# Expert output scatter: marking the empty slot rows, redirecting them to valid token rows, and dropping the `bounds_check` argument for the later slots

A Trainium2 kernel in raw Bass, reviewed for correctness before it was run.

## The reference

~~~python
import numpy as np
import jax
import jax.numpy as jnp
def _softmax(x, axis=-1):
    return jax.nn.softmax(x, axis=axis)
def _gelu(x):
    return jax.nn.gelu(x, approximate=True)
def _silu(x):
    return jax.nn.silu(x)
def _sigmoid(x):
    return jax.nn.sigmoid(x)
def _layernorm(x, axis=-1, eps=1e-05):
    m = jnp.mean(x, axis=axis, keepdims=True)
    v = jnp.var(x, axis=axis, keepdims=True)
    return (x - m) / jnp.sqrt(v + eps)
def _scatter_add(tgt, idx, src, axis=0):
    return tgt.at[idx].add(src)
def _segment_sum(src, seg, n):
    return jax.ops.segment_sum(src, seg, n)
kernel_name = 'mk_prb_d1_jaxref_r8_52eec8'
def setup_inputs(seed: int=0):
    np.random.seed(seed)
    _w = jnp.asarray
    def _L0_attn_setup():
        import jax, jax.numpy as jnp
        import numpy as np
        D = 128
        H = 16
        DK = D // H
        CHUNK = 64
        EPS = 1e-05
        def _layernorm_noaffine(k):
            mu = jnp.mean(k, axis=-1, keepdims=True)
            var = jnp.mean((k - mu) ** 2, axis=-1, keepdims=True)
            return (k - mu) / jnp.sqrt(var + EPS)
        def _linear_attn(x, W_qkv, W_o):
            B, L, Dm = x.shape
            qkv = (x @ W_qkv).reshape(B, L, 3, H, DK)
            q, k, v = (qkv[:, :, 0], qkv[:, :, 1], qkv[:, :, 2])
            k = _layernorm_noaffine(k)
            nC = L // CHUNK
            to_chunks = lambda t: t.reshape(B, nC, CHUNK, H, DK).transpose(1, 0, 2, 3, 4)
            qc, kc, vc = (to_chunks(q), to_chunks(k), to_chunks(v))
            causal = jnp.tril(jnp.ones((CHUNK, CHUNK), dtype=bool))
            def step(S, chunk):
                q_c, k_c, v_c = chunk
                inter = jnp.einsum('bhde,bthe->bthd', S, q_c)
                scores = jnp.einsum('bthd,bshd->bhts', q_c, k_c)
                scores = jnp.where(causal, scores, 0.0)
                intra = jnp.einsum('bhts,bshd->bthd', scores, v_c)
                S = S + jnp.einsum('bthd,bthe->bhde', v_c, k_c)
                return (S, inter + intra)
            S0 = jnp.zeros((B, H, DK, DK), dtype=x.dtype)
            _, ys = jax.lax.scan(step, S0, (qc, kc, vc))
            y = ys.transpose(1, 0, 2, 3, 4).reshape(B, L, Dm)
            return y @ W_o
        key = jax.random.key(seed)
        k1, k2, k3 = jax.random.split(key, 3)
        x = jax.random.normal(k1, (4, 512, D), dtype=jnp.float32)
        W_qkv = jax.random.normal(k2, (D, 3 * D), dtype=jnp.float32) * 0.02
        W_o = jax.random.normal(k3, (D, D), dtype=jnp.float32) * 0.02
        return {'x': x, 'W_qkv': W_qkv, 'W_o': W_o}
    _L0_attn_in = _L0_attn_setup()
    def _L0_ffn_setup():
        import jax, jax.numpy as jnp
        import numpy as np
        E, D, F = (8, 128, 512)
        LN_EPS = 1e-05
        key = jax.random.key(seed)
        k = jax.random.split(key, 8)
        x = jax.random.normal(k[0], (4, 256, D), jnp.float32)
        centroids = jax.random.normal(k[1], (E, D), jnp.float32) * 0.1
        ln_g = jnp.ones((E, D), jnp.float32)
        ln_b = jnp.zeros((E, D), jnp.float32)
        w1 = jax.random.normal(k[2], (E, F, D), jnp.float32) * (1.0 / np.sqrt(D))
        b1 = jnp.zeros((E, F), jnp.float32)
        w2 = jax.random.normal(k[3], (E, D, F), jnp.float32) * (1.0 / np.sqrt(F))
        b2 = jnp.zeros((E, D), jnp.float32)
        return {'input_features': x, 'centroids': centroids, 'ln_g': ln_g, 'ln_b': ln_b, 'w1': w1, 'b1': b1, 'w2': w2, 'b2': b2}
    _L0_ffn_in = _L0_ffn_setup()
    _d = {'L0_attn_x': _L0_attn_in['x'], 'L0_attn_W_qkv': _L0_attn_in['W_qkv'], 'L0_attn_W_o': _L0_attn_in['W_o'], 'L0_ffn_centroids': _L0_ffn_in['centroids'], 'L0_ffn_ln_g': _L0_ffn_in['ln_g'], 'L0_ffn_ln_b': _L0_ffn_in['ln_b'], 'L0_ffn_w1': _L0_ffn_in['w1'], 'L0_ffn_b1': _L0_ffn_in['b1'], 'L0_ffn_w2': _L0_ffn_in['w2'], 'L0_ffn_b2': _L0_ffn_in['b2']}
    _x0 = _d['L0_attn_x']
    _d['L0_attn_x'] = jax.random.normal(jax.random.fold_in(jax.random.key(seed), 1), (8, 1024, 128), dtype=_x0.dtype)
    del _x0
    return _d
def reference(L0_attn_x, L0_attn_W_qkv, L0_attn_W_o, L0_ffn_centroids, L0_ffn_ln_g, L0_ffn_ln_b, L0_ffn_w1, L0_ffn_b1, L0_ffn_w2, L0_ffn_b2):
    def _L0_attn_ref(x, W_qkv, W_o):
        import jax, jax.numpy as jnp
        import numpy as np
        D = 128
        H = 16
        DK = D // H
        CHUNK = 64
        EPS = 1e-05
        def _layernorm_noaffine(k):
            mu = jnp.mean(k, axis=-1, keepdims=True)
            var = jnp.mean((k - mu) ** 2, axis=-1, keepdims=True)
            return (k - mu) / jnp.sqrt(var + EPS)
        def _linear_attn(x, W_qkv, W_o):
            B, L, Dm = x.shape
            qkv = (x @ W_qkv).reshape(B, L, 3, H, DK)
            q, k, v = (qkv[:, :, 0], qkv[:, :, 1], qkv[:, :, 2])
            k = _layernorm_noaffine(k)
            nC = L // CHUNK
            to_chunks = lambda t: t.reshape(B, nC, CHUNK, H, DK).transpose(1, 0, 2, 3, 4)
            qc, kc, vc = (to_chunks(q), to_chunks(k), to_chunks(v))
            causal = jnp.tril(jnp.ones((CHUNK, CHUNK), dtype=bool))
            def step(S, chunk):
                q_c, k_c, v_c = chunk
                inter = jnp.einsum('bhde,bthe->bthd', S, q_c)
                scores = jnp.einsum('bthd,bshd->bhts', q_c, k_c)
                scores = jnp.where(causal, scores, 0.0)
                intra = jnp.einsum('bhts,bshd->bthd', scores, v_c)
                S = S + jnp.einsum('bthd,bthe->bhde', v_c, k_c)
                return (S, inter + intra)
            S0 = jnp.zeros((B, H, DK, DK), dtype=x.dtype)
            _, ys = jax.lax.scan(step, S0, (qc, kc, vc))
            y = ys.transpose(1, 0, 2, 3, 4).reshape(B, L, Dm)
            return y @ W_o
        return _linear_attn(x, W_qkv, W_o)
    def _L0_ffn_ref(input_features, centroids, ln_g, ln_b, w1, b1, w2, b2):
        import jax, jax.numpy as jnp
        import numpy as np
        E, D, F = (8, 128, 512)
        LN_EPS = 1e-05
        x = input_features.reshape(-1, D)
        aff = jax.lax.stop_gradient(x) @ centroids.T
        assign = jnp.argmax(aff, axis=1)
        onehot = jax.nn.one_hot(assign, E, dtype=x.dtype)
        mu = jnp.mean(x, axis=-1, keepdims=True)
        var = jnp.mean((x - mu) ** 2, axis=-1, keepdims=True)
        xhat = (x - mu) * jax.lax.rsqrt(var + LN_EPS)
        xn = xhat[None, :, :] * ln_g[:, None, :] + ln_b[:, None, :]
        h = jax.nn.relu(jnp.einsum('etd,efd->etf', xn, w1) + b1[:, None, :])
        y = x[None, :, :] + jnp.einsum('etf,edf->etd', h, w2) + b2[:, None, :]
        alpha = jax.nn.sigmoid(x @ centroids.T)
        a = alpha.T[:, :, None]
        gated = a * y + (1.0 - a) * x[None, :, :]
        out = jnp.einsum('te,etd->td', onehot, gated)
        return out.reshape(input_features.shape)
    x = L0_attn_x
    xn = _layernorm(x, axis=-1)
    x = x + _L0_attn_ref(xn, L0_attn_W_qkv, L0_attn_W_o) + _L0_ffn_ref(xn, L0_ffn_centroids, L0_ffn_ln_g, L0_ffn_ln_b, L0_ffn_w1, L0_ffn_b1, L0_ffn_w2, L0_ffn_b2)
    return x
_drawn_inputs = setup_inputs
def setup_inputs(seed=0):
    import zlib
    import numpy as np
    out = dict(_drawn_inputs(seed))
    spreads = {'L0_ffn_ln_g': (1.0, 0.2),
     'L0_ffn_ln_b': (0.0, 0.364),
     'L0_ffn_b1': (0.0, 0.375),
     'L0_ffn_b2': (0.0, 0.271)}
    factors = {}
    for name, (base, spread) in spreads.items():
        noise = np.random.default_rng([zlib.crc32(name.encode()), seed]).standard_normal(out[name].shape)
        drawn = base * np.exp(spread * noise) if base else spread * noise
        out[name] = jnp.asarray(drawn.astype(out[name].dtype))
    for name, factor in factors.items():
        out[name] = (out[name] * factor).astype(out[name].dtype)
    return out
~~~

## The kernel before

This version passed the check below.

Parts that the change does not touch are left out, as marked.

~~~python
import concourse.bass as bass
from concourse import mybir
from contextlib import ExitStack
F32, BF16 = mybir.dt.float32, mybir.dt.bfloat16
I32, U32 = mybir.dt.int32, mybir.dt.uint32
ALU = mybir.AluOpType
ACT = mybir.ActivationFunctionType
AX = mybir.AxisListType.X
def reach(eng, sem, value):
    if value > 0:
        eng.wait_ge(sem, value)
def moe_attention_kernel(nc, x, w_qkv, w_o, centroids, ln_g, ln_b, w1, b1, w2, b2, out):
    B, L, D = x.shape
    E, F, _ = w1.shape
    P = 128
    H = 16
    DK = D // H
    NCH = L // P
    NT = B * NCH
    NTOK = B * L
    HALF = B // 2
    NQ = NT // HALF
    G = 4
    J = H // G
    FC = F // P
    NS = NT + E - 1
    ROW = D + 4
    RING = 8
    ROUNDS = (NS + RING - 1) // RING
    DEEP = 16
    EPS = 1e-5
    BATCH = G * HALF
    NB = NT // BATCH
    CH = 64
    NC = P // CH
    PAIRS = J // 2
    LATE = 9
    RT = 72
    assert RT >= NTOK // P + 1
    PAIR = 2
    NH = NT // PAIR
    ROUTED = LATE * HALF // PAIR
    STEPS = [(0, 0, B // 2), (0, B // 2, B)] + [(c, 0, B) for c in range(1, NCH)]
    RAW = 3
    x_v = x.rearrange("b (c p) d -> p c b d", p=P)
    slots_d = nc.dram_tensor("slots_d", ((E * RT + 1) * P, ROW), F32, kind="Internal").ap()
    out_v = out.rearrange("b (c p) d -> p c b d", p=P)
    slots_v = slots_d.rearrange("(k p) r -> p k r", p=P)
    out_rows = out.rearrange("b l d -> (b l) d")
    ctx = ExitStack()
    with ctx:
        def sb(name, shape, dt=F32):
            return ctx.enter_context(nc.sbuf_tensor(name, shape, dt))
        def sem(name):
            return ctx.enter_context(nc.semaphore(name))
        S = {}
        def s(name):
            if name not in S:
                S[name] = sem(name)
            return S[name]
        def bcast(v, axis, n):
            shape = list(v.shape)
            return v.unsqueeze(axis).to_broadcast(shape[:axis] + [n] + shape[axis:])
        WE = F + FC * D
        CW = B * D
# ... lines 66 to 70 left out
        WSC = 2 + (3 * WE + CW - 1) // CW
        assert E * D <= CW and WSC <= NCH - 1
        rows = sb("rows", [P, NT, ROW])
        xT = sb("xT", [P, NT, P])
# ... lines 75 to 84 left out
        NSM = E * FC + 3 * E
# ... lines 86 to 104 left out
        TW = NC * PAIRS * CH
        pr = sb("pr", [P, 2, G, PAIR * TW])
        y = sb("y", [P, 2, HALF * P])
        SW = J * DK
        GW = 64
# ... lines 110 to 125 left out
        notbefore = sb("notbefore", [P, P], BF16)
        onesb = sb("onesb", [P, P], BF16)
        desc = sb("desc", [P, E])
        iot_i = sb("iot_i", [P, NS], I32)
        iotk = sb("iotk", [P, NS])
        cnt = sb("cnt", [P, 2, E])
        cnt_i = sb("cnt_i", [P, E], I32)
        before = sb("before", [P, E, E])
        ahead = sb("ahead", [P, E, E])
        base = sb("base", [P, E], BF16)
        tail0_i = sb("tail0_i", [P, E], I32)
        tail_i = sb("tail_i", [P, E], I32)
        fold = sb("fold", [P, FC])
        id_i = sb("id_i", [P, NT], I32)
        tmp_nt = sb("tmp_nt", [P, NT])
        tmp_nt2 = sb("tmp_nt2", [P, NT])
        top = sb("top", [P, NT])
        pos_i = sb("pos_i", [P, NT], I32)
        eid_i = sb("eid_i", [P, NS + RING], I32)
        place = sb("place", [P, NS + 1])
        place_i = sb("place_i", [P, NS + 1], I32)
        xs = rows[:, 0:DEEP, :]
        empty = sb("empty", [P, ROW])
        xss = wide[:, 0:2 * D].rearrange("p (a d) -> p a d", a=2)
        xsT = wide[:, 2 * D:4 * D].rearrange("p (a d) -> p a d", a=2)
        assert NS * E >= 4 * D
        room = qx[:, :, :, :, :].rearrange("p a i j t -> p (a i j t)")
        ht = room[:, 0:2 * F].rearrange("p (a f) -> p a f", a=2)
        ye = room[:, 2 * F:2 * F + DEEP * D].rearrange("p (k d) -> p k d", d=D)
        yb = room[:, 2 * F + DEEP * D:2 * F + DEEP * D + 2 * D].rearrange("p (a d) -> p a d", a=2)
        BANK = 512
        sc = ctx.enter_context(nc.psum_tensor("sc", [P, G * BANK], F32))
        SC = [sc[:, g * BANK:(g + 1) * BANK] for g in range(G)]
        banks = [ctx.enter_context(nc.psum_tensor(f"bank{i}", [P, BANK], F32)) for i in range(4)]
        FA, FB, Y = banks[0], banks[1], banks[2:4]
        RANK = HALF * GW
        def own_columns(up, par, c):
            v = vz[CH * up:CH * (up + 1), par, c, 0, 0, 0, 2 * DK * up:2 * DK * up + DK]
            return bass.AP(tensor=vz, offset=v.offset,
                           ap=[[2 * NC * HALF * G * PAIRS * SW, CH], [PAIRS * SW, HALF * G], [SW + DK, PAIRS], [1, DK]])
        def values_of(up, c):
            return vp[CH * c:CH * (c + 1), :].rearrange("p (q j d) -> p q j d", j=J, d=DK)[:, :, 2 * up:2 * up + 2, :]
        def by_act(h):
            return 1 if h < ROUTED else 0
        def inner(k):
            return SC[2 + k % 2] if k else FA
        def out_early(n):
            return n % 2 == 1 and n < 9
        block = ctx.enter_context(nc.Block())
        def expert_registers(eng):
            return [eng.alloc_register(f"expert{j}") for j in range(RING + 4)]
        def load_experts(eng, regs, i):
            eng.load(regs, eid_i[0:1, RING * i:RING * i + RING + 4])
            return [eng.snap(r, min_val=0, max_val=E - 1) for r in regs]
        @block.sync
        def _(sp):
            def load_tokens(c):
                sp.dma_start(xin[:, c, :, :], x_v[:, c, :, :]).then_inc(s(f"x_in{c + 1}"), 16)
            def load_w1(e):
                reach(sp, s("w1_ps"), e - RAW + 1)
                reach(sp, s("b1_fold"), e - RAW + 1)
                sp.dma_start(w1raw[:, e % RAW, :, :], w1.rearrange("e (c p) d -> p e c d", p=P)[:, e, :, :])\
                  .then_inc(s(f"w_in{e % RAW}"), 16)
            def load_w2(e):
                reach(sp, s("w2_ps"), e - RAW + 1)
                sp.dma_start(w2raw[:, e % RAW, :], w2.rearrange("e d f -> d e f")[:, e, :])\
                  .then_inc(s(f"w_in{e % RAW}"), 16)
            def fill_tails():
                sp.wait_ge(s("zero_ready"), 2)
                sp.dma_start(slots_d[E * RT * P:(E * RT + 1) * P, :], empty[:, :]).then_inc(s("tails"), 16)
                sp.wait_ge(s("tail_ready"), 1)
                regs = [sp.alloc_register(f"tail{e}") for e in range(E)]
                sp.load(regs, tail_i[0:1, 0:E])
                for e in range(E):
                    row = sp.snap(regs[e], min_val=0, max_val=((E - 1) * RT + RT - 1) * P)
                    sp.dma_start(slots_d[bass.ds(row, P), :], empty[:, :]).then_inc(s("tails"), 16)
            for st, (c, lo, hi) in enumerate(STEPS[:2]):
                sp.dma_start(xin[:, c, lo:hi, :], x_v[:, c, lo:hi, :]).then_inc(s(f"x_in{st}"), 16)
            sp.dma_start(wqkv[:, :], w_qkv).then_inc(s("wqkv_in"), 16)
            sp.dma_start(small[0:E * FC, :], b1.rearrange("e (c p) -> (e c) p", p=P)).then_inc(s("small_in"), 16)
            sp.dma_start(small[E * FC:E * FC + E, :], centroids).then_inc(s("small_in"), 16)
            sp.dma_start(small[E * FC + E:E * FC + 2 * E, :], ln_g).then_inc(s("small_in"), 16)
            sp.dma_start(small[E * FC + 2 * E:NSM, :], ln_b).then_inc(s("small_in"), 16)
            load_tokens(1)
            sp.dma_start(wo[:, :], w_o).then_inc(s("wo_in"), 16)
            load_tokens(2)
            load_tokens(3)
            def store_quad(n):
                c, half = n // 2, n % 2
                sp.wait_ge(s("res_ready"), n + 1)
# ... lines 216 to 220 left out
            for n in range(NQ - 1):
                e = n - 5 if 5 <= n < 5 + RAW else n - 9 + RAW if n >= 9 and n - 9 + RAW < E else None
                sp.wait_ge(s("kT_ps"), n + 2)
                if n + 4 < NCH:
# ... lines 225 to 228 left out
                if n == 8:
                    stored(n - 1)
                    sp.dma_start(b2b, b2.partition_broadcast(P)).then_inc(s("b2_in"), 16)
                if e is not None:
                    load_w1(e)
                if n and out_early(n):
                    store_quad(n - 1)
                sp.wait_ge(s("v_ps"), n + 2)
                if e is not None:
                    load_w2(e)
                if n and not out_early(n):
                    store_quad(n - 1)
                if n == LATE + 1:
                    fill_tails()
            tiles = [sp.alloc_register(f"tile{j}") for j in range(RING)]
            def load_slots(i):
                last = min(RING, NS - RING * i)
                sp.load(tiles[0:last], place_i[0:1, RING * i:RING * i + last])
                for j in range(last):
                    k = RING * i + j
                    a = k % DEEP
                    tile = sp.snap(tiles[j], min_val=0, max_val=E * RT)
                    reach(sp, s(f"out_done{a}"), 16 * (k // DEEP))
                    sp.dma_start(xs[:, a, :], slots_v[:, bass.ds(tile, 1), :]).then_inc(s(f"se_in{a}"), 16)
            sp.wait_ge(s("eid_ready"), 1)
            sp.wait_ge(s("tails"), 16 * (E + 1))
            for a in range(2):
                sp.wait_ge(s(f"scattered{a}"), 16 * NT // 2)
            load_slots(0)
            store_quad(NQ - 2)
            store_quad(NQ - 1)
            for i in range(1, ROUNDS):
                load_slots(i)
            for a in range(DEEP):
                sp.wait_ge(s(f"out_done{a}"), 16 * ((NS - a + DEEP - 1) // DEEP))
        @block.gpsimd
        def _(pool):
            pool.memset(ident[:, :], 0.0).then_inc(s("pool_c"), 1)
            pool.memset(causal[:, :], 1.0).then_inc(s("pool_c"), 1)
            pool.memset(headmask[:, :], 1.0).then_inc(s("pool_c"), 1)
            pool.memset(ones_v[:, :], 1.0).then_inc(s("pool_c"), 1)
            pool.memset(empty[:, :], 0.0).then_inc(s("zero_ready"), 1)
            pool.wait_ge(s("pool_c"), 4)
            pool.affine_select(out=ident[:, :], in_=ident[:, :], compare_op=ALU.not_equal, fill=1.0, base=0,
                               pattern=[[-1, P]], channel_multiplier=1).then_inc(s("ident_ready"), 1)
            pool.affine_select(out=causal[:, :], in_=causal[:, :], compare_op=ALU.is_ge, fill=0.0, base=CH,
                               pattern=[[1, CH]], channel_multiplier=-1).then_inc(s("pool_m"), 1)
            hm = headmask[:, :].rearrange("p (h d) -> p h d", d=DK)
            pool.affine_select(out=hm, in_=hm, compare_op=ALU.is_ge, fill=0.0, base=0,
                               pattern=[[-DK, H], [0, DK]], channel_multiplier=1).then_inc(s("pool_m"), 1)
            pool.affine_select(out=ones_v[:, :], in_=ones_v[:, :], compare_op=ALU.is_ge, fill=0.0, base=-1,
                               pattern=[[1, P]], channel_multiplier=-1).then_inc(s("pool_m"), 1)
            pool.wait_ge(s("pool_m"), 2)
            pool.affine_select(out=hm, in_=hm, compare_op=ALU.is_ge, fill=0.0, base=DK - 1,
                               pattern=[[DK, H], [0, DK]], channel_multiplier=-1).then_inc(s("pool_m"), 1)
            pool.affine_select(out=causal[0:CH, :], in_=causal[0:CH, :], compare_op=ALU.is_ge, fill=0.0, base=0,
                               pattern=[[1, CH]], channel_multiplier=-1).then_inc(s("pool_m"), 1)
            pool.iota(iot_i[:, :], [[1, NS]], base=0, channel_multiplier=0).then_inc(s("pool_m"), 1)
            pool.iota(id_i[:, :].rearrange("p (c b) -> p c b", b=B), [[P, NCH], [L, B]], base=0,
                      channel_multiplier=1).then_inc(s("pool_m"), 1)
            pool.iota(tail0_i[:, :], [[RT * P, E]], base=0, channel_multiplier=0).then_inc(s("pool_m"), 1)
            pool.wait_ge(s("zero_ready"), 1)
            pool.memset(empty[:, D + 2:D + 3].bitcast(I32), NTOK).then_inc(s("zero_ready"), 1)
            pool.wait_ge(s("pool_m"), 8)
            pool.wait_ge(s("lnx_dve"), 2)
            for c in range(NC):
                pool.memset(vz[:, 1, c, :, :, :, :], 0.0).then_inc(s("vz_zero1"), 1)
            pool.wait_ge(s("vz_zero1"), NC)
            sent = [0]
            def ln_norm(st, tiles):
                c = STEPS[st][0]
                pool.wait_ge(s("rstd_ready"), st + 1)
                for b in tiles:
                    t = c * B + b
                    last = pool.tensor_scalar(rows[:, t, 0:D], xin[:, c, b, :], mv[:, t, 0:1], rstd[:, t:t + 1],
                                              ALU.subtract, ALU.mult)
                last.then_inc(s("lnx_pool"), 1)
            def values_own(n):
                pool.wait_ge(s("v_sb"), n + 1)
                reach(pool, s("av_ps"), 2 * (n - 1))
                if n == 0:
                    pool.wait_ge(s("vz_zero0"), NC)
                reach(pool, s("pr_even"), min(2 * n, ROUTED))
                for a in range(2):
                    reach(pool, s(f"scattered{a}"), 16 * ((sent[0] + 1 - a) // 2))
# ... lines 314 to 320 left out
            def send_rows(count):
                for t in range(sent[0], min(NT, sent[0] + count)):
                    if t % BATCH == 0:
                        pool.wait_ge(s("route_done"), t // BATCH + 1)
                        pool.wait_ge(s("rows_done"), t // BATCH + 1)
                    pool.indirect_dma_start(slots_d, bass.IndirectOffsetOnAxis(ap=pos_i[:, t:t + 1], axis=0),
                                            rows[:, t, :], None)\
                        .then_inc(s(f"scattered{t % 2}"), 16)
                    sent[0] = t + 1
            def state_middle(n):
# ... lines 331 to 333 left out
                if n < 2:
                    pool.tensor_copy(smid[:, :, :], dstate[:, 0, :, :]).then_inc(s("smid_ready"), 1)
                else:
                    pool.tensor_tensor(smid[:, :, :], state[:, half * HALF:(half + 1) * HALF, :], dstate[:, 0, :, :],
                                       ALU.add).then_inc(s("smid_ready"), 1)
            def state_end(n):
                half = n % 2
# ... lines 341 to 343 left out
                pool.tensor_tensor(state[:, half * HALF:(half + 1) * HALF, :], smid[:, :, :], dstate[:, 1, :, :],
                                   ALU.add).then_inc(s("state_ready"), 1)
            values_own(0)
            for h in range(ROUTED):
                n = h // 2
                mask_scores(h)
                if h % 2 == 0:
# ... lines 351 to 354 left out
                    if n + 1 < NCH:
                        ln_norm(n + 2, range(4))
                        ln_norm(n + 2, (4,))
                    else:
                        pool.wait_ge(s("q_ps"), n + 2)
                        send_rows(1)
                else:
                    if n + 1 >= NCH:
                        send_rows(1)
# ... lines 364 to 367 left out
            for h in range(ROUTED, NH):
                n = h // 2
                pool.wait_ge(s("sc_ps"), h + 1)
                send_rows(1)
                if h % 2 == 0:
                    pool.wait_ge(s("av_ps"), h)
                    send_rows(1)
                    if n + 1 < NQ:
                        pool.wait_ge(s("q_ps"), n + 2)
                        send_rows(1)
                elif n + 1 < NQ:
                    pool.wait_ge(s("v_ps"), n + 2)
                    send_rows(1)
                    pool.wait_ge(s("out_ps"), n)
                    send_rows(1)
                    pool.wait_ge(s("w2_ps"), n - 6)
                    send_rows(1)
            assert sent[0] == NT
            for half in range(2):
                pool.wait_ge(s(f"attn_out{half}"), 16 * NCH)
            def scatter_out(k):
                a = k % DEEP
                pool.wait_ge(s("ye_ready"), k + 1)
                pool.indirect_dma_start(out_rows,
                                        bass.IndirectOffsetOnAxis(ap=xs[:, a, D + 2:D + 3].bitcast(U32), axis=0),
                                        ye[:, a, :], None, bounds_check=NTOK - 1, oob_is_err=False,
                                        compute_op=ALU.add).then_inc(s(f"out_done{a}"), 16)
            for k in range(NS):
                scatter_out(k)
        @block.scalar
        def _(act):
            def ln_root(st):
                c, lo, hi = STEPS[st]
                act.wait_ge(s("mv_ready"), st + 1)
                if c >= 2:
                    act.wait_ge(s("rstd_ready"), c)
                nc.scalar.activation(std[:, c % 2, lo:hi], mv[:, c * B + lo:c * B + hi, 1], ACT.Sqrt, bias=eps[:, 0:1])\
                    .then_inc(s("std_ready"), 1)
            def ln_norm(st, tiles):
                c = STEPS[st][0]
                act.wait_ge(s("nmr_ready"), st + 1)
                for b in tiles:
                    t = c * B + b
                    last = nc.scalar.activation(rows[:, t, 0:D], xin[:, c, b, :], ACT.Identity, bias=nmr[:, t:t + 1],
                                                scale=rstd[:, t:t + 1])
                last.then_inc(s("lnx_act"), 1)
            def xT_copy(u, bank):
                act.wait_ge(s("xT_ps"), u + 1)
# ... lines 416 to 560 left out
            def se_gates(i):
                last = min(RING, NS - RING * i)
                for j in range(last):
                    k = RING * i + j
                    act.wait_ge(s(f"se_in{k % DEEP}"), 16 * (k // DEEP + 1))
                a = RING * i % DEEP
                nc.scalar.activation(xs[:, a:a + last, D + 1], xs[:, a:a + last, D + 1], ACT.Sigmoid)\
                    .then_inc(s("gates"), 1)
            act.wait_ge(s("eid_ready"), 1)
            regs = expert_registers(act)
# ... lines 571 to 589 left out
        def _(dve):
            chain = [0]
            def link(ins):
                chain[0] += 1
                ins.then_inc(s("dve_chain"), 1)
# ... lines 595 to 643 left out
            nc.vector.tensor_reduce(out=gmask[:, :], in_=headmask[:, :].rearrange("p (g k) -> p k g", g=G), axis=AX,
                                    op=ALU.add).then_inc(s("masks_ready"), 1)
            ln_inverse(0)
            ln_shift(0)
# ... lines 648 to 668 left out
            def k_var(n):
                dve.wait_ge(s("sq_ready"), n + 1)
                nc.vector.tensor_reduce(out=kvar[:, :], in_=sq[:, :].rearrange("p (h d) -> p h d", d=DK), axis=AX,
                                        op=ALU.add).then_inc(s("kvar_ready"), 1)
            def k_rstd(n):
                dve.wait_ge(s("kstd_ready"), n + 1)
# ... lines 675 to 704 left out
            def state_steps(n):
                st = state[:, (n % 2) * HALF:(n % 2 + 1) * HALF, :]
                dve.wait_ge(s("dsta_sb"), n + 1)
                reach(dve, s("inter_ps"), n)
                nc.vector.tensor_tensor(smid[:, :, :], st, dstate[:, 0, :, :], ALU.add).then_inc(s("smid_ready"), 1)
                if n < NQ - 2:
                    dve.wait_ge(s("smid_ready"), n + 1)
                    dve.wait_ge(s("dstb_sb"), n + 1)
                    reach(dve, s("intera_ps"), n - 1)
                    nc.vector.tensor_tensor(st, smid[:, :, :], dstate[:, 1, :, :], ALU.add).then_inc(s("state_ready"), 1)
            def result(n):
                half = n % 2
# ... lines 717 to 720 left out
            def b1_fold(e):
# ... lines 722 to 728 left out
                nc.vector.tensor_tensor(b1T[:, e * FC:(e + 1) * FC], smallT[:, e * FC:(e + 1) * FC], fold[:, :],
                                        ALU.add).then_inc(s("b1_fold"), 1)
            def over_e(v):
                return bcast(v, 2, E)
# ... lines 733 to 739 left out
            def choose(b):
                tiles = slice(b * BATCH, (b + 1) * BATCH)
                dve.wait_ge(s("aff_sb"), b + 1)
                link(nc.vector.tensor_reduce(out=rows[:, tiles, D + 1], in_=aff[:, tiles, :], axis=AX, op=ALU.max))
                link(nc.vector.tensor_tensor(rt1[:, :, :], aff[:, tiles, :], over_e(rows[:, tiles, D + 1]), ALU.is_ge))
                link(nc.vector.tensor_tensor(rt1[:, :, :], rt1[:, :, :], over_t(desc[:, :], BATCH), ALU.mult))
                link(nc.vector.tensor_reduce(out=top[:, tiles], in_=rt1[:, :, :], axis=AX, op=ALU.max))
                link(nc.vector.tensor_tensor(ohb[:, tiles, :], rt1[:, :, :], over_e(top[:, tiles]), ALU.is_equal))
            def count(b):
                first = b * BATCH
                cur = ohb[:, first:first + BATCH, :]
                step = 1
                while step < BATCH:
                    last_step = 2 * step == BATCH
                    nxt = total[:, first:first + BATCH, :] if last_step else scan[:, 0 if step in (1, 4) else 1, :, :]
                    nc.vector.tensor_copy(nxt[:, 0:step, :], cur[:, 0:step, :])
                    ins = nc.vector.tensor_tensor(nxt[:, step:BATCH, :], cur[:, step:BATCH, :],
                                                  cur[:, 0:BATCH - step, :], ALU.add)
                    if last_step and b == 0:
                        ins.then_inc(s("counted"), 1)
                    else:
                        link(ins)
                    cur = nxt
                    step *= 2
                if b:
                    dve.wait_ge(s("counted"), b)
                    nc.vector.tensor_tensor(cur, cur, over_t(total[:, first - 1, :], BATCH), ALU.add)\
                        .then_inc(s("counted"), 1)
            def second_norm(b):
                tiles = slice(b * BATCH, (b + 1) * BATCH)
                link(nc.vector.tensor_tensor(tmp_nt[:, tiles], rstd[:, tiles], rstd[:, tiles], ALU.mult))
                nc.vector.tensor_tensor(tmp_nt[:, tiles], tmp_nt[:, tiles], mv[:, tiles, 1], ALU.mult)\
                    .then_inc(s("var2_ready"), 1)
# ... lines 773 to 776 left out
            def ranks(b):
                dve.wait_ge(s("rank_ps"), b + 1)
                if b == NB - 1:
                    link(nc.vector.tensor_scalar(cnt_i[:, :], FA[:, RANK + BATCH * E:RANK + BATCH * E + E], float(P - 1), None, ALU.add))
                nc.vector.tensor_tensor(rank[:, :, :], FA[:, RANK:RANK + BATCH * E].rearrange("p (t e) -> p t e", e=E),
                                        ohb[:, b * BATCH:(b + 1) * BATCH, :], ALU.mult).then_inc(s("rank_sb"), 1)
            def places(b):
                tiles = slice(b * BATCH, (b + 1) * BATCH)
                dve.wait_ge(s("rank_sb"), b + 1)
                link(nc.vector.tensor_reduce(out=top[:, tiles], in_=rank[:, :, :], axis=AX, op=ALU.add))
                nc.vector.tensor_copy(pos_i[:, tiles], top[:, tiles]).then_inc(s("route_done"), 1)
            def tiles_of_experts():
                nc.vector.scalar_tensor_tensor(out=tail_i[:, :], in0=cnt_i[:, :], scalar=float(1 - P), in1=tail0_i[:, :],
                                               op0=ALU.add, op1=ALU.add).then_inc(s("tail_ready"), 1)
                dve.wait_ge(s("tail_ready"), 1)
                link(nc.vector.tensor_scalar(cnt_i[:, :], cnt_i[:, :], 7, None, ALU.arith_shift_right))
                link(nc.vector.tensor_copy(cnt[:, 0, :], cnt_i[:, :]))
                link(nc.vector.tensor_tensor(ahead[:, :, :], over_t(cnt[:, 0, :], E), before[:, :, :], ALU.mult))
                link(nc.vector.tensor_reduce(out=cnt[:, 1, :], in_=ahead[:, :, :], axis=AX, op=ALU.add))
                link(nc.vector.tensor_tensor(cnt[:, 1, :], cnt[:, 0, :], cnt[:, 1, :], ALU.add))
            def slots_begun():
                link(nc.vector.tensor_scalar(cnt[:, 0, :], cnt[:, 0, :], -1.0, float(RT), ALU.mult, ALU.add))
                link(nc.vector.tensor_tensor(eidf, over_t(cnt[:, 1, :], NS), bcast(iotk[:, :], 2, E), ALU.is_le))
            def experts_of_slots():
                link(nc.vector.tensor_reduce(out=place[:, 0:NS], in_=eidf, axis=AX, op=ALU.add))
                link(nc.vector.tensor_scalar(eid_i[:, 2:NS + 2], place[:, 0:NS], float(E - 1), None, ALU.min))
            def places_of_slots():
                link(nc.vector.tensor_tensor(eidf, eidf, over_t(cnt[:, 0, :], NS), ALU.mult))
            def slots_placed():
                link(nc.vector.tensor_reduce(out=place[:, 0:NS], in_=eidf, axis=AX, op=ALU.add))
                link(nc.vector.tensor_tensor(place[:, 0:NS], place[:, 0:NS], iotk[:, :], ALU.add))
                nc.vector.tensor_scalar(place_i[:, 0:NS], place[:, 0:NS], float(E * RT), None, ALU.min)\
                    .then_inc(s("eid_ready"), 1)
            def se_scale(k):
                a = k % DEEP
                dve.wait_ge(s(f"se_in{a}"), 16 * (k // DEEP + 1))
                reach(dve, s("sex_ps"), k - 1)
                nc.vector.tensor_scalar(xss[:, k % 2, :], xs[:, a, 0:D], xs[:, a, D:D + 1], None, ALU.mult)\
                    .then_inc(s("xss_ready"), 1)
            def se_weights(k, e):
                reach(dve, s("d_ps"), k - 2)
                nc.vector.tensor_copy(ws[:, k % 3, :], wts[:, bass.ds(e * WE, WE)]).then_inc(s("ws_ready"), 1)
            def se_shift(k, e):
                a = k % DEEP
                reach(dve, s("ye_ready"), k - 1)
                dve.wait_ge(s("gates"), k // RING + 1)
                nc.vector.scalar_tensor_tensor(out=yb[:, k % 2, :], in0=b2b[:, e, :], scalar=xs[:, a, D + 1:D + 2],
                                               in1=xs[:, a, 0:D], op0=ALU.mult, op1=ALU.add).then_inc(s("yb_ready"), 1)
            def se_result(k):
                a = k % DEEP
                reach(dve, s(f"out_done{a}"), 16 * (k // DEEP))
                dve.wait_ge(s("yb_ready"), k + 1)
                dve.wait_ge(s("d_ps"), k + 1)
                nc.vector.scalar_tensor_tensor(out=ye[:, a, :], in0=banks[k % 2][:, 0:D],
                                               scalar=xs[:, a, D + 1:D + 2], in1=yb[:, k % 2, :], op0=ALU.mult,
                                               op1=ALU.add).then_inc(s("ye_ready"), 1)
            kT_copy(0)
            ln_stats(2, range(4))
            kn_copy(0)
            ln_stats(2, range(4, B))
            k_var(0)
            ln_moments(2)
            k_rstd(0)
            v_scale(0, Y[1])
            nc.vector.tensor_scalar(notbefore[:, :], ones_v[:, :], 1.0, None, ALU.subtract)
            nc.vector.tensor_copy(iotk[:, :], iot_i[:, :])
            nc.vector.tensor_copy(rows[:, :, D + 2].bitcast(I32), id_i[:, :])
            for h in range(NH):
                n = h // 2
                more = n + 1 < NQ
                norm = n + 1 < NCH
                stat = n + 2 < NCH
                if h % 2 == 0:
                    if n == NQ - 1:
                        b1_fold(E - 1)
                        dstate_first(n)
                        score_mask(h)
                    else:
                        score_mask(h)
                        dstate_first(n)
# ... lines 857 to 881 left out
                    if n == LATE + 4:
                        slots_placed()
                    if n and out_early(n):
                        result(n - 1)
                    if n >= 8 and n + 1 < NQ:
                        b1_fold(n - 8)
                else:
                    if more:
                        k_var(n + 1)
# ... lines 891 to 894 left out
                    if n == NQ - 1:
# ... lines 896 to 902 left out
                        se_scale(1)
                    if n and not out_early(n):
                        result(n - 1)
                    if n == NQ - 2:
                        regs = expert_registers(dve)
                        dve.wait_ge(s("eid_ready"), 1)
                        e = load_experts(dve, regs, 0)
                    if n in (2, 4, 6, 8):
                        count(n // 2 - 1)
                        second_rstd(n // 2 - 1)
                    if stat:
                        ln_stats(n + 3, range(4, B))
                        ln_moments(n + 3)
                    if n < 8 and n % 2 == 1:
                        aff_copy(n // 2)
                    if n == 7:
                        second_norm(NB - 1)
                        choose(NB - 1)
            se_scale(2)
            result(NQ - 1)
            dve.wait_ge(s("sc_ps"), NH)
            dve.wait_ge(s("b2_in"), 16)
            for i in range(ROUNDS):
                if i:
                    e = load_experts(dve, regs, i)
                for a in range(min(RING, NS - RING * i)):
                    k = RING * i + a
                    if k + 3 < NS:
                        se_scale(k + 3)
                    se_shift(k, e[a + 2])
                    if k > 0:
                        se_result(k - 1)
                    if k + 2 < NS:
                        se_weights(k + 2, e[a + 4])
            se_result(NS - 1)
        @block.tensor
        def _(pe):
            mm = nc.tensor.matmul
            pe.wait_ge(s("ident_ready"), 1)
            def keep_busy(count):
                for _ in range(count):
                    nc.tensor.transpose(SC[3][:, 0:P], ident[:, :], ident[:, :])
            keep_busy(22)
            def small_transpose():
                pe.wait_ge(s("small_in"), 64)
                nc.tensor.transpose(Y[1][:, 0:NSM], small[:, :], ident[0:NSM, 0:NSM]).then_inc(s("small_ps"), 1)
            def x_transpose(u, bank):
                pe.wait_ge(s("lnx_act") if u < 2 else s("lnx_pool"), u + 1 if u < 2 else u - 1)
                if u >= 2 and u % 2:
                    pe.wait_ge(s("lnx_act"), u // 2 + 2)
                if u < 2 or u % 2:
                    pe.wait_ge(s("lnx_dve"), u + 1 if u < 2 else u // 2 + 2)
                for i in range(HALF):
                    last = nc.tensor.transpose(bank[:, i * P:(i + 1) * P], rows[:, HALF * u + i, 0:D], ident[:, :])
# ... lines 957 to 972 left out
            def first_left(n):
                pe.wait_ge(s("xT_sb") if n + 1 < NCH else s("w1_sb"), 2 * n + 3 if n + 1 < NCH else n - 6)
            def second_left(n):
                pe.wait_ge(s("xT_sb") if n + 1 < NCH else s("w2_sb"), 2 * n + 4 if n + 1 < NCH else n - 6)
            def q_project(n):
                if n:
                    pe.wait_ge(s("dstb_sb"), min(n, NQ - 2))
                if n in (4, 6, 8, 10):
                    pe.wait_ge(s("rank_sb"), n // 2 - 1)
# ... lines 982 to 1011 left out
            def state_step(n):
# ... lines 1013 to 1015 left out
                if n == 0:
                    pe.wait_ge(s("qT_sb"), 1)
                    pe.wait_ge(s("xT_sb"), 2)
                else:
                    first_left(n - 1)
                if n == 1:
# ... lines 1022 to 1076 left out
            def products(h):
                n = h // 2
                half = n % 2
                if h % 2 == 0:
                    pe.wait_ge(s("dsta_sb"), n + 1)
                    pe.wait_ge(s("vz_own"), n + 1)
                    pe.wait_ge(s("vz_across"), n + 1)
                pe.wait_ge(s("pr_even"), min(h + 1, ROUTED))
                pe.wait_ge(s("so_sb"), h + 1)
                for b in range(PAIR):
# ... lines 1087 to 1168 left out
            def se_trans(k):
                pe.wait_ge(s("xss_ready"), k + 1)
                reach(pe, s("sex_sb"), k - 1)
                to = SC[k % 2][:, 0:P] if k > 1 else FB[:, k * P:(k + 1) * P]
                nc.tensor.transpose(to, xss[:, k % 2, :], ident[:, :]).then_inc(s("sex_ps"), 1)
            def se_up(k):
                pe.wait_ge(s("sex_sb"), k + 1)
# ... lines 1176 to 1205 left out
_INS = ["L0_attn_x", "L0_attn_W_qkv", "L0_attn_W_o", "L0_ffn_centroids", "L0_ffn_ln_g", "L0_ffn_ln_b", "L0_ffn_w1",
        "L0_ffn_b1", "L0_ffn_w2", "L0_ffn_b2"]
def kernel(**inputs):
# ... lines 1209 to 1214 left out
    for name in _INS:
        a = _np.ascontiguousarray(inputs[name])
        arrays[f"in_{name}_dram"] = a
        args.append(nc.dram_tensor(f"in_{name}_dram", a.shape, _mybir.dt.from_np(a.dtype), kind="ExternalInput").ap())
    args.append(nc.dram_tensor("out_dram", inputs["L0_attn_x"].shape, _mybir.dt.from_np(_np.dtype("float32")),
# ... lines 1220 to 1224 left out
~~~

## The change

Slots from `PLAIN` = 32 onward are scattered into `out` without the `bounds_check` argument. Empty rows carry a flag of 1.0 in column D+3. For those rows the vector engine sets the gate to 0 and replaces the out-of-range token id with a real one, `spare`, the smallest id that the partition held in the first 16 slots. The row then adds zero to a valid row of `out`, and the earlier slots keep the form with `bounds_check`.

~~~diff
--- before.py
+++ after.py
@@ -27,8 +27,10 @@
     ROW = D + 4
     RING = 8
     ROUNDS = (NS + RING - 1) // RING
     DEEP = 16
+    PLAIN = 2 * DEEP
+    assert DEEP > E and PLAIN % RING == 0
     EPS = 1e-5
     BATCH = G * HALF
     NB = NT // BATCH
     CH = 64
@@ -143,8 +145,10 @@
         pos_i = sb("pos_i", [P, NT], I32)
         eid_i = sb("eid_i", [P, NS + RING], I32)
         place = sb("place", [P, NS + 1])
         place_i = sb("place_i", [P, NS + 1], I32)
+        firsts = sb("firsts", [P, DEEP + 1])
+        spare = sb("spare", [P, 1], I32)
         xs = rows[:, 0:DEEP, :]
         empty = sb("empty", [P, ROW])
         xss = wide[:, 0:2 * D].rearrange("p (a d) -> p a d", a=2)
         xsT = wide[:, 2 * D:4 * D].rearrange("p (a d) -> p a d", a=2)
@@ -190,9 +194,9 @@
                 reach(sp, s("w2_ps"), e - RAW + 1)
                 sp.dma_start(w2raw[:, e % RAW, :], w2.rearrange("e d f -> d e f")[:, e, :])\
                   .then_inc(s(f"w_in{e % RAW}"), 16)
             def fill_tails():
-                sp.wait_ge(s("zero_ready"), 2)
+                sp.wait_ge(s("zero_ready"), 3)
                 sp.dma_start(slots_d[E * RT * P:(E * RT + 1) * P, :], empty[:, :]).then_inc(s("tails"), 16)
                 sp.wait_ge(s("tail_ready"), 1)
                 regs = [sp.alloc_register(f"tail{e}") for e in range(E)]
                 sp.load(regs, tail_i[0:1, 0:E])
@@ -248,8 +252,10 @@
                     k = RING * i + j
                     a = k % DEEP
                     tile = sp.snap(tiles[j], min_val=0, max_val=E * RT)
                     reach(sp, s(f"out_done{a}"), 16 * (k // DEEP))
+                    if k == DEEP:
+                        sp.wait_ge(s("spare_ready"), 1)
                     sp.dma_start(xs[:, a, :], slots_v[:, bass.ds(tile, 1), :]).then_inc(s(f"se_in{a}"), 16)
             sp.wait_ge(s("eid_ready"), 1)
             sp.wait_ge(s("tails"), 16 * (E + 1))
             for a in range(2):
@@ -288,8 +294,9 @@
                       channel_multiplier=1).then_inc(s("pool_m"), 1)
             pool.iota(tail0_i[:, :], [[RT * P, E]], base=0, channel_multiplier=0).then_inc(s("pool_m"), 1)
             pool.wait_ge(s("zero_ready"), 1)
             pool.memset(empty[:, D + 2:D + 3].bitcast(I32), NTOK).then_inc(s("zero_ready"), 1)
+            pool.memset(empty[:, D + 3:D + 4], 1.0).then_inc(s("zero_ready"), 1)
             pool.wait_ge(s("pool_m"), 8)
             pool.wait_ge(s("lnx_dve"), 2)
             for c in range(NC):
                 pool.memset(vz[:, 1, c, :, :, :, :], 0.0).then_inc(s("vz_zero1"), 1)
@@ -387,12 +394,16 @@
                 pool.wait_ge(s(f"attn_out{half}"), 16 * NCH)
             def scatter_out(k):
                 a = k % DEEP
                 pool.wait_ge(s("ye_ready"), k + 1)
-                pool.indirect_dma_start(out_rows,
-                                        bass.IndirectOffsetOnAxis(ap=xs[:, a, D + 2:D + 3].bitcast(U32), axis=0),
-                                        ye[:, a, :], None, bounds_check=NTOK - 1, oob_is_err=False,
-                                        compute_op=ALU.add).then_inc(s(f"out_done{a}"), 16)
+                to = bass.IndirectOffsetOnAxis(ap=xs[:, a, D + 2:D + 3].bitcast(U32), axis=0)
+                if k < PLAIN:
+                    pool.indirect_dma_start(out_rows, to, ye[:, a, :], None, bounds_check=NTOK - 1, oob_is_err=False,
+                                            compute_op=ALU.add).then_inc(s(f"out_done{a}"), 16)
+                else:
+                    pool.wait_ge(s("all_real"), (k - PLAIN) // RING + 1)
+                    pool.indirect_dma_start(out_rows, to, ye[:, a, :], None, compute_op=ALU.add)\
+                        .then_inc(s(f"out_done{a}"), 16)
             for k in range(NS):
                 scatter_out(k)
         @block.scalar
         def _(act):
@@ -829,8 +840,25 @@
                 dve.wait_ge(s("d_ps"), k + 1)
                 nc.vector.scalar_tensor_tensor(out=ye[:, a, :], in0=banks[k % 2][:, 0:D],
                                                scalar=xs[:, a, D + 1:D + 2], in1=yb[:, k % 2, :], op0=ALU.mult,
                                                op1=ALU.add).then_inc(s("ye_ready"), 1)
+            def spare_rows():
+                for a in range(DEEP):
+                    dve.wait_ge(s(f"se_in{a}"), 16)
+                link(nc.vector.tensor_copy(firsts[:, 0:DEEP], xs[:, :, D + 2].bitcast(I32)))
+                link(nc.vector.tensor_reduce(out=firsts[:, DEEP:DEEP + 1], in_=firsts[:, 0:DEEP], axis=AX, op=ALU.min))
+                nc.vector.tensor_copy(spare[:, :], firsts[:, DEEP:DEEP + 1]).then_inc(s("spare_ready"), 1)
+            def empty_rows(i):
+                last = min(RING, NS - RING * i)
+                a = RING * i % DEEP
+                dve.wait_ge(s("gates"), i + 1)
+                for j in range(last):
+                    dve.wait_ge(s(f"se_in{a + j}"), 16 * (RING * i // DEEP + 1))
+                none = xs[:, a:a + last, D + 3].bitcast(U32)
+                nc.vector.copy_predicated(xs[:, a:a + last, D + 1], none, empty[:, 0:last])
+                nc.vector.copy_predicated(xs[:, a:a + last, D + 2].bitcast(I32), none,
+                                          spare[:, :].to_broadcast([P, last])).then_inc(s("all_real"), 1)
+                dve.wait_ge(s("all_real"), (RING * i - PLAIN) // RING + 1)
             kT_copy(0)
             ln_stats(2, range(4))
             kn_copy(0)
             ln_stats(2, range(4, B))
@@ -924,8 +952,12 @@
             dve.wait_ge(s("b2_in"), 16)
             for i in range(ROUNDS):
                 if i:
                     e = load_experts(dve, regs, i)
+                if i == 1:
+                    spare_rows()
+                if RING * i >= PLAIN:
+                    empty_rows(i)
                 for a in range(min(RING, NS - RING * i)):
                     k = RING * i + a
                     if k + 3 < NS:
                         se_scale(k + 3)
~~~

## The check

The check is the build for the chip, then a run in the instruction-level simulator with its race detector on. The run must end, and the outputs must be finite and agree with the reference within bounds. The ways it can end:

A. it passes
B. a data race: two accesses to the same memory (SBUF, PSUM or DRAM) that nothing orders, a PSUM bank conflict among them
C. a semaphore race: a wait that different increments can meet, or an increment or clear that is not ordered with a wait and can change what the wait sees
D. deadlock or hang: instructions wait on each other for ever, whether the build finds the cycle, the simulator stops, or the run times out
E. NaN or inf turns up in an output or on the way
F. wrong values: finite, but they differ from the reference by more than the check allows
G. a read of memory that was never written or still holds another tile's data, or an access out of bounds
H. the build refuses the kernel: no space, an operand or instruction that the hardware rules do not allow, or a check of the builder such as low-precision accumulation
I. the chip stops the program with an error

## The review, before the run

Constants: NT = 64, E = 8, NS = 71, RING = 8, ROUNDS = 9, DEEP = 16, PLAIN = 32. `empty_rows` runs for rounds 4 to 8.

**Accumulates into `out` (least trusted).** Every empty row in slot k ≥ 32 now adds 0 to row `spare[p]`.
- Within one DMA the indices stay unique. `spare[p]` is a different token for each p, and it comes from slots 0..15, so it never equals a real token of slot k ≥ 32.
- Against the real add in slots 0..15, order exists. `se_result(16..31)` waits `out_done{a}` ≥ 16 for every a, and `ye_ready` ≥ 33 follows those waits. A zero add therefore cannot swallow a real one.
- Between two late slots nothing orders the adds. Expert counts that are not multiples of 128 leave about 68 used tiles, so roughly slots 68..70 are wholly empty. All of them hit the same 128 rows. `se_result(k)` waits only for slot k−16, so these read-modify-writes overlap.
- The values survive, because each writes back what it read. The Trainium skill's DMA page, "DMA: Bandwidth & Descriptors", nevertheless asks for a semaphore wait between accumulates on the same bytes.
- A detector that resolves indirect rows and does not order one queue's DMAs would report a race. The old kernel already left indirect writes to `slots_d` unordered with the tail DMAs, so whole-tensor treatment is excluded. Whether exact rows are tracked cannot be read from the code.

**Is `spare` a real token?** Each expert has at most one partial tile, so at most 8 of the first 16 slots are partial and at least 8 are full. The minimum is below NTOK = 8192 in every partition. Ids are exact in fp32.

**Flag column.** `empty[:, D + 3:D + 4]` becomes 1.0. Real rows need 0 in `rows[:, :, D + 3]`. No visible line writes it, so a left-out line must. If the column stayed unwritten, the scatter into `slots_d` would read memory that was never written. The old scatter already read the full `ROW`, which makes an existing zero fill likely.

**`zero_ready`.** Three Pool increments meet the SP wait for 3. The D+3 memset follows Pool's wait for the full memset. The later read of `empty[:, 0:last]` by the vector engine is ordered through SP and `se_in`.

**`spare_rows`.** It runs in round 1 and waits `se_in{a}` ≥ 16 for all 16 buffers. SP reaches slots 8..15 after `store_quad(NQ - 1)`, whose `result(NQ - 1)` precedes the loop. SP holds slot 16 until `spare_ready`, so no id is overwritten early. No cycle.

**`empty_rows` counts.** `se_in` targets are 48 for rounds 4 and 5, 64 for rounds 6 and 7, and 80 for round 8 (last = 7). Slots 32..39 need scatters 16..23. The vector engine has already issued results through 30, so the loads can proceed. `all_real` runs 1..5, matching Pool's `(k - PLAIN) // RING + 1`.

**Gate.** The wait for `gates` ≥ i+1 orders the sigmoid before the predicated write. It now precedes `se_scale(8i+3)`. That deadlocks only if ScalarE's `se_gates(i)` sits behind work on slot 8i+3. `se_scale(8i+2)` was issued in the previous round, so a lookahead of two is safe. That loop is left out of view.

**Same-engine order.** The closing `all_real` wait covers both predicated copies before `se_shift` reads D+1. `firsts` is linked. `spare` is separated from its reader by later `yb_ready` waits.

**Numerics.** An empty row has x = 0 and gate = 0. Both `yb` and `ye` are then exactly 0 for a finite bank.

**Bounds.** The tails cover cnt..cnt+127 and unused slots use tile E*RT, so every late id is in range.

**Build.** Operands of `copy_predicated` share shape [P, last], start partition 0 and 4-byte dtypes. The two new tensors hold 72 bytes per partition.

The strongest suspicion is the overlapping zero adds. They are harmless in value, and the unordered indirect writes were accepted before.

A 0.53, B 0.30, C 0.01, D 0.04, E 0.01, F 0.06, G 0.02, H 0.02, I 0.01

Forecast: A

## The result

The version failed with a data race.

~~~text
RaceCondition: Single-core race (core 0)
READ(out_dram) without proper synchronization with prior op WRITE(out_dram) that updates out_done9 to 48, but this READ only waited on out_done9 >= 32. Both are SDMA packets (numbered per (queue, engine) ring, over the whole run, in the order their producers registered them): prior is packet #105 on SWDGE queue 0 (qPoolDynamic) engine 15; current is packet #112 on SWDGE queue 0 (qPoolDynamic) engine 15: same ring (engine 15), but no packet from #105 up to (not including) #112 carries DMB, and a bit on the later packet itself orders nothing before it. Remedy: DMB on the earlier packet (or one b [cut]
Prior Instruction I-1467 :  PL DMACopy out=[dt.float32@out_dram_set:[[128, 8192], [1, 128]]] in=[dt.float32@qx_set+2176:[[4096, 128], [1, 128]], dt.uint32@rows_set+1318:[[8448, 128], [1, 1]], R[Pool_last_index_1465]] queue=qPoolDynamic mode=Copy oob_is_err=True cce_op=AluOpType.add single_packet=False ant_dge_precooked=False  update:S[out_done9]+=16
Current Instruction I-1502 :  PL DMACopy out=[dt.float32@out_dram_set:[[128, 8192], [1, 128]]] in=[dt.float32@qx_set+1024:[[4096, 128], [1, 128]], dt.uint32@rows_set+130:[[8448, 128], [1, 1]], R[Pool_last_index_1500]] queue=qPoolDynamic mode=Copy oob_is_err=True cce_op=AluOpType.add single_packet=False ant_dge_precooked=False  update:S[out_done0]+=16
~~~

## The repair

A later version passed the same check. Against the failing version:

~~~diff
--- before.py
+++ after.py
@@ -23,19 +23,19 @@
     G = 4
     J = H // G
     FC = F // P
     NS = NT + E - 1
     ROW = D + 4
     RING = 8
     ROUNDS = (NS + RING - 1) // RING
     DEEP = 16
     PLAIN = 2 * DEEP
-    assert DEEP > E and PLAIN % RING == 0
+    assert DEEP - E >= RING == 8 and PLAIN % RING == 0
     EPS = 1e-5
     BATCH = G * HALF
     NB = NT // BATCH
     CH = 64
     NC = P // CH
     PAIRS = J // 2
     LATE = 9
     RT = 72
     assert RT >= NTOK // P + 1
@@ -140,20 +140,20 @@
         fold = sb("fold", [P, FC])
         id_i = sb("id_i", [P, NT], I32)
         tmp_nt = sb("tmp_nt", [P, NT])
         tmp_nt2 = sb("tmp_nt2", [P, NT])
         top = sb("top", [P, NT])
         pos_i = sb("pos_i", [P, NT], I32)
         eid_i = sb("eid_i", [P, NS + RING], I32)
         place = sb("place", [P, NS + 1])
         place_i = sb("place_i", [P, NS + 1], I32)
-        firsts = sb("firsts", [P, DEEP + 1])
-        spare = sb("spare", [P, 1], I32)
+        firsts = sb("firsts", [P, DEEP + RING])
+        spare = sb("spare", [P, RING], I32)
         xs = rows[:, 0:DEEP, :]
         empty = sb("empty", [P, ROW])
         xss = wide[:, 0:2 * D].rearrange("p (a d) -> p a d", a=2)
         xsT = wide[:, 2 * D:4 * D].rearrange("p (a d) -> p a d", a=2)
         assert NS * E >= 4 * D
         room = qx[:, :, :, :, :].rearrange("p a i j t -> p (a i j t)")
         ht = room[:, 0:2 * F].rearrange("p (a f) -> p a f", a=2)
         ye = room[:, 2 * F:2 * F + DEEP * D].rearrange("p (k d) -> p k d", d=D)
         yb = room[:, 2 * F + DEEP * D:2 * F + DEEP * D + 2 * D].rearrange("p (a d) -> p a d", a=2)
@@ -395,18 +395,20 @@
             def scatter_out(k):
                 a = k % DEEP
                 pool.wait_ge(s("ye_ready"), k + 1)
                 to = bass.IndirectOffsetOnAxis(ap=xs[:, a, D + 2:D + 3].bitcast(U32), axis=0)
                 if k < PLAIN:
                     pool.indirect_dma_start(out_rows, to, ye[:, a, :], None, bounds_check=NTOK - 1, oob_is_err=False,
                                             compute_op=ALU.add).then_inc(s(f"out_done{a}"), 16)
                 else:
                     pool.wait_ge(s("all_real"), (k - PLAIN) // RING + 1)
+                    if k >= PLAIN + RING:
+                        pool.wait_ge(s(f"out_done{(k - RING) % DEEP}"), 16 * ((k - RING) // DEEP + 1))
                     pool.indirect_dma_start(out_rows, to, ye[:, a, :], None, compute_op=ALU.add)\
                         .then_inc(s(f"out_done{a}"), 16)
             for k in range(NS):
                 scatter_out(k)
         @block.scalar
         def _(act):
             def ln_root(st):
                 c, lo, hi = STEPS[st]
                 act.wait_ge(s("mv_ready"), st + 1)
@@ -838,31 +840,32 @@
                 reach(dve, s(f"out_done{a}"), 16 * (k // DEEP))
                 dve.wait_ge(s("yb_ready"), k + 1)
                 dve.wait_ge(s("d_ps"), k + 1)
                 nc.vector.scalar_tensor_tensor(out=ye[:, a, :], in0=banks[k % 2][:, 0:D],
                                                scalar=xs[:, a, D + 1:D + 2], in1=yb[:, k % 2, :], op0=ALU.mult,
                                                op1=ALU.add).then_inc(s("ye_ready"), 1)
             def spare_rows():
                 for a in range(DEEP):
                     dve.wait_ge(s(f"se_in{a}"), 16)
-                link(nc.vector.tensor_copy(firsts[:, 0:DEEP], xs[:, :, D + 2].bitcast(I32)))
-                link(nc.vector.tensor_reduce(out=firsts[:, DEEP:DEEP + 1], in_=firsts[:, 0:DEEP], axis=AX, op=ALU.min))
-                nc.vector.tensor_copy(spare[:, :], firsts[:, DEEP:DEEP + 1]).then_inc(s("spare_ready"), 1)
+                link(nc.vector.tensor_scalar(firsts[:, 0:DEEP], xs[:, :, D + 2].bitcast(I32), -1.0, None, ALU.mult))
+                link(nc.vector.max(firsts[:, DEEP:DEEP + RING], firsts[:, 0:DEEP]))
+                nc.vector.tensor_scalar(spare[:, :], firsts[:, DEEP:DEEP + RING], -1.0, None, ALU.mult)\
+                    .then_inc(s("spare_ready"), 1)
             def empty_rows(i):
                 last = min(RING, NS - RING * i)
                 a = RING * i % DEEP
                 dve.wait_ge(s("gates"), i + 1)
                 for j in range(last):
                     dve.wait_ge(s(f"se_in{a + j}"), 16 * (RING * i // DEEP + 1))
                 none = xs[:, a:a + last, D + 3].bitcast(U32)
                 nc.vector.copy_predicated(xs[:, a:a + last, D + 1], none, empty[:, 0:last])
                 nc.vector.copy_predicated(xs[:, a:a + last, D + 2].bitcast(I32), none,
-                                          spare[:, :].to_broadcast([P, last])).then_inc(s("all_real"), 1)
+                                          spare[:, 0:last]).then_inc(s("all_real"), 1)
                 dve.wait_ge(s("all_real"), (RING * i - PLAIN) // RING + 1)
             kT_copy(0)
             ln_stats(2, range(4))
             kn_copy(0)
             ln_stats(2, range(4, B))
             k_var(0)
             ln_moments(2)
             k_rstd(0)
             v_scale(0, Y[1])
~~~

## Which parts matter

Each of these was run through the same check:

- the repair without its part at lines 32 to 32 (from `assert DEEP > E and PLAIN % RING == 0`) of the failing version: passed the check
- only the part of the repair at lines 149 to 150 (from `firsts = sb("firsts", [P, DEEP + 1])`) of the failing version: was refused by the build ("AssertionError: tensor_copy free size mismatch: AP[0] has 8 elements per partition, AP[1] has 1 elements per partition /   line 1253, in kernel: moe_attention_kernel(nc, *args) /   line 600, in moe_attention_kernel: @block.vector")
- only the part of the repair at lines 847 to 849 (from `link(nc.vector.tensor_copy(firsts[:, 0:DEEP], xs[:, :, D + 2].bitcast(`) of the failing version: was refused by the build ("IndexError: slice (Some(16), Some(24), None) for dimension 1 is out of range [0, 17] for [128, 17] /   line 1254, in kernel: moe_attention_kernel(nc, *args) /   line 600, in moe_attention_kernel: @block.vector")
- only the part of the repair at lines 859 to 859 (from `spare[:, :].to_broadcast([P, last])).then_inc(s("all_real"), 1)`) of the failing version: was refused by the build ("IndexError: slice (Some(0), Some(8), None) for dimension 1 is out of range [0, 1] for [128, 1] /   line 1253, in kernel: moe_attention_kernel(nc, *args) /   line 600, in moe_attention_kernel: @block.vector")
- the repair without its part at lines 149 to 150 (from `firsts = sb("firsts", [P, DEEP + 1])`) of the failing version: was refused by the build ("IndexError: slice (Some(16), Some(24), None) for dimension 1 is out of range [0, 17] for [128, 17] /   line 1256, in kernel: moe_attention_kernel(nc, *args) /   line 602, in moe_attention_kernel: @block.vector")
- the repair without its part at lines 847 to 849 (from `link(nc.vector.tensor_copy(firsts[:, 0:DEEP], xs[:, :, D + 2].bitcast(`) of the failing version: was refused by the build ("AssertionError: tensor_copy free size mismatch: AP[0] has 8 elements per partition, AP[1] has 1 elements per partition /   line 1255, in kernel: moe_attention_kernel(nc, *args) /   line 602, in moe_attention_kernel: @block.vector")

## Why

**The fault.** `empty_rows` rewrites the id of every flagged row in slots 32 and up from one column per partition: `spare[:, :].to_broadcast([P, last])`. Any two such slots that are both empty in partition p therefore accumulate into the same row of `out`. Before the change, an empty row carried id `NTOK`, and `bounds_check=NTOK - 1` with `oob_is_err=False` dropped it. Scatters then touched disjoint rows and needed no mutual order.

**The two instructions.**
- The index operand lies at `rows_set+1318` for the prior instruction. That is 9·132 + 130, so a = 9.
- The current one is at 130, so a = 0.
- Buffer 9 serves slots 9, 25, 41 and 57, and its third scatter brings `out_done9` to 48, so the prior is slot 41.
- The current one has `oob_is_err=True`, which among the scatters into `out` the changed code has only for k ≥ 32. With a = 0 that leaves slots 32, 48 and 64.
- Slot 32 comes before slot 41. By slot 64, `se_result(57)` has already waited for `out_done9` ≥ 48. The current instruction is therefore slot 48.
- Packets #105 and #112 are seven apart, which matches 48 − 41.

**What ordered them.** Pool waits for `ye_ready` ≥ 49 and an `all_real` count. The vector engine's last wait on buffer 9 before then is in `se_result(41)`: `reach(dve, s(f"out_done{a}"), 16 * (k // DEEP))`, which is 32. That is the "only waited on out_done9 >= 32" of the message. It proves slot 25 finished, not slot 41. An accumulate reads its destination, so slot 48's READ meets slot 41's unfinished WRITE. Sharing queue and ring does not help, because no packet between them carries a barrier.

The expert counts are not printed. Slots 41 and 48 are probably the partial last tiles of two experts, since ranks fill a tile from partition 0 and leave the high partitions empty in both.

**The repair.** Two parts work together.
- `spare` becomes `RING` columns. `nc.vector.max` over the negated ids yields the eight smallest, and slot k uses column k % 8 through `spare[:, 0:last]`. Slots 41 and 48 now use columns 1 and 0, which are different rows. Late slots meet on a row only when they lie a multiple of eight apart.
- `pool.wait_ge(s(f"out_done{(k - RING) % DEEP}"), 16 * ((k - RING) // DEEP + 1))` makes slot k wait for the full count of slot k − 8, and by chaining for all earlier slots on that column. Slots 32 to 39 use eight different columns and need no wait.

This is a cure: unordered scatters no longer share a row, and those that share one are ordered by a completion semaphore. That slots such as 47 and 48 remain unordered and pass shows that the check distinguishes rows.

**The parts.** The repair without the new assert passed, so with these constants that line changes nothing; it guards the condition that at least eight of the first sixteen slots are full and that `RING` is the eight values taken from `max`. The declarations, the `spare_rows` arithmetic and the `spare[:, 0:last]` operand depend on each other in shape. Each alone was refused by the build, as was the repair without the declarations or without the arithmetic. Those refusals say nothing about the race.

**Not settled.** The Pool wait was neither removed nor tried alone. Alone it would make slot 48 wait for slot 40, not 41, so by the code it could not order the reported pair (not run). Whether this data set has two empty slots exactly eight apart, so that the check needs the wait, is also not shown.

## On a chip

Probably no wrong value in this kernel: by the code both overlapping adds are zero, so each writes back what it read, and the row's real add in slots 0 to 15 has completed by then. The pattern itself is unsafe: the Trainium skill's "DMA: Bandwidth & Descriptors" says that a write landing between an accumulate's read and its write is lost, even from the same ring, and asks for a semaphore wait. No chip run is shown.

## The review in hindsight

The review named the cause and chose another letter. It wrote "Between two late slots nothing orders the adds", that `se_result(k)` waits only for slot k−16, and that a detector which resolves indirect rows and does not order one queue's DMAs would report a race. It gave B 0.30 and forecast A.

The step that went wrong is the last: "They are harmless in value, and the unordered indirect writes were accepted before." Equal value does not answer a race check. The accepted writes were also not a precedent: in the old code real token ids are unique and the empty id `NTOK` was dropped by `bounds_check=NTOK - 1`, so the scatters into `out` never shared a row. The `slots_d` scatters and tails, which the review cited, are disjoint as well, since the tails begin after each expert's count. Acceptance of disjoint rows is what row tracking would give; it was no evidence that overlap is tolerated.

It also illustrated the overlap only with the wholly empty slots 68 to 70. Partial tiles of different experts share high partitions too, and the reported pair was 41 and 48.

## What to carry to other kernels

When a change replaces a dropped out-of-range index by a dummy in-range one, list every DMA that now names the dummy row and find the completion wait between each pair. Adding zero does not excuse the overlap: an accumulate still reads and writes its destination, and sharing a queue or ring does not order it. Earlier unordered scatters that passed are a precedent only if they could also meet on a row. Rotating the dummy over N distinct rows still leaves slots a multiple of N apart to be ordered by a wait, and so does each dummy row's own real add against the dummy adds.
